# Signalling of the layer-norm outputs between VectorE, ScalarE, Pool and TensorE: the `ln_normed` and `rstd_sign` semaphores and the counts awaited on them

A Trainium2 kernel in raw Bass, reviewed for correctness before it was run.

## The reference

~~~python
import numpy as np
import jax
import jax.numpy as jnp
def _softmax(x, axis=-1):
    return jax.nn.softmax(x, axis=axis)
def _gelu(x):
    return jax.nn.gelu(x, approximate=True)
def _silu(x):
    return jax.nn.silu(x)
def _sigmoid(x):
    return jax.nn.sigmoid(x)
def _layernorm(x, axis=-1, eps=1e-05):
    m = jnp.mean(x, axis=axis, keepdims=True)
    v = jnp.var(x, axis=axis, keepdims=True)
    return (x - m) / jnp.sqrt(v + eps)
def _scatter_add(tgt, idx, src, axis=0):
    return tgt.at[idx].add(src)
def _segment_sum(src, seg, n):
    return jax.ops.segment_sum(src, seg, n)
kernel_name = 'mk_flamingo_gated_d2_seqx_r8_64de3c'
def setup_inputs(seed: int=0):
    np.random.seed(seed)
    _w = jnp.asarray
    def _rec_inputs():
        import jax
        import jax.numpy as jnp
        _rk = jax.random.key(seed)
        x = -0.0005207 + 1.001 * jax.random.normal(jax.random.fold_in(_rk, 1), (2, 256, 128), jnp.float32)
        _lenS = 256 - jax.random.randint(jax.random.fold_in(_rk, 7), (2,), 0, max(1, 256 // 4) + 1, jnp.int32)
        _lenS2 = 512 - jax.random.randint(jax.random.fold_in(_rk, 8), (2,), 0, max(1, 512 // 4) + 1, jnp.int32)
        _ctx_1024P = jax.random.normal(jax.random.fold_in(_rk, 11), (2, 16, 128), jnp.float32)
        _ctx_1024c = jax.random.dirichlet(jax.random.fold_in(_rk, 511), 0.3 * jnp.ones((16,), jnp.float32), (2, 512))
        _ctx_1024t = jnp.einsum('bsk,bkd->bsd', _ctx_1024c, _ctx_1024P)
        _ctx_1024t = _ctx_1024t * jax.lax.rsqrt(jnp.mean(jnp.square(_ctx_1024t)) + 1e-12) * 0.953939
        ctx_1024 = 2.81802e-05 + 1.00001 * (_ctx_1024t + 0.3 * jax.random.normal(jax.random.fold_in(_rk, 611), (2, 512, 128), jnp.float32))
        _g = jax.random.normal(jax.random.fold_in(_rk, 9001), (2, 2), jnp.float32)
        _g = jnp.sign(_g) * jnp.maximum(jnp.abs(_g), 1.0) + (_g == 0) * 1.0
        g_xattn = _g[0]
        g_ffn = _g[1]
        return (x, ctx_1024, g_xattn, g_ffn)
    x, ctx_1024, g_xattn, g_ffn = _rec_inputs()
    def _L0_xattn_setup():
        import jax, jax.numpy as jnp
        import numpy as np
        E = 128
        H = 16
        D = E // H
        key = jax.random.key(seed)
        ks = jax.random.split(key, 12)
        B, Tq, Tk = (2, 128, 1024)
        s = 0.02
        return {'hidden_states': jax.random.normal(ks[0], (B, Tq, E), jnp.float32), 'key_value_states': jax.random.normal(ks[1], (B, Tk, E), jnp.float32), 'Wq': jax.random.normal(ks[2], (E, E), jnp.float32) * s, 'bq': jnp.zeros((E,), jnp.float32), 'Wk': jax.random.normal(ks[3], (E, E), jnp.float32) * s, 'bk': jnp.zeros((E,), jnp.float32), 'Wv': jax.random.normal(ks[4], (E, E), jnp.float32) * s, 'bv': jnp.zeros((E,), jnp.float32), 'Wo': jax.random.normal(ks[5], (E, E), jnp.float32) * s, 'bo': jnp.zeros((E,), jnp.float32), 'stride': 16}
    _L0_xattn_all = _L0_xattn_setup()
    _L0_xattn_in = {k: v for k, v in _L0_xattn_all.items() if k in ('Wq', 'bq', 'Wk', 'bk', 'Wv', 'bv', 'Wo', 'bo')}
    del _L0_xattn_all
    def _L0_ffn_setup():
        import jax, jax.numpy as jnp
        import numpy as np
        B, S, D = (4, 512, 128)
        DD = 4 * D
        N_EXPERTS = 8
        CAPACITY = 1.0
        LN_EPS = 1e-05
        key = jax.random.key(seed)
        ks = jax.random.split(key, 8)
        s1 = 1.0 / np.sqrt(D)
        s2 = 1.0 / np.sqrt(DD)
        return {'x': jax.random.normal(ks[0], (B, S, D), jnp.float32), 'gate_w': jax.random.normal(ks[1], (N_EXPERTS, D), jnp.float32) * 0.02, 'ln_w': jnp.ones((D,), jnp.float32), 'ln_b': jnp.zeros((D,), jnp.float32), 'fc1s': jax.random.normal(ks[2], (N_EXPERTS, DD, D), jnp.float32) * s1, 'b1s': jax.random.normal(ks[3], (N_EXPERTS, DD), jnp.float32) * s1, 'fc2s': jax.random.normal(ks[4], (N_EXPERTS, D, DD), jnp.float32) * s2, 'b2s': jax.random.normal(ks[5], (N_EXPERTS, D), jnp.float32) * s2}
    _L0_ffn_all = _L0_ffn_setup()
    _L0_ffn_in = {k: v for k, v in _L0_ffn_all.items() if k in ('gate_w', 'ln_w', 'ln_b', 'fc1s', 'b1s', 'fc2s', 'b2s')}
    del _L0_ffn_all
    def _L1_xattn_setup():
        import jax, jax.numpy as jnp
        import numpy as np
        NUM_HEADS = 16
        D_MODEL = 128
        D_K = D_MODEL // NUM_HEADS
        def _split_heads(x):
            B, S, _ = x.shape
            return x.reshape(B, S, NUM_HEADS, D_K).transpose(0, 2, 1, 3)
        key = jax.random.key(seed)
        ks = jax.random.split(key, 11)
        B, S, D = (1, 512, D_MODEL)
        scale = 1.0 / np.sqrt(D)
        return {'Q': jax.random.normal(ks[0], (B, S, D), jnp.float32), 'K': jax.random.normal(ks[1], (B, S, D), jnp.float32), 'V': jax.random.normal(ks[2], (B, S, D), jnp.float32), 'W_Q': jax.random.normal(ks[3], (D, D), jnp.float32) * scale, 'b_Q': jax.random.normal(ks[4], (D,), jnp.float32) * 0.02, 'W_K': jax.random.normal(ks[5], (D, D), jnp.float32) * scale, 'b_K': jax.random.normal(ks[6], (D,), jnp.float32) * 0.02, 'W_V': jax.random.normal(ks[7], (D, D), jnp.float32) * scale, 'b_V': jax.random.normal(ks[8], (D,), jnp.float32) * 0.02, 'W_O': jax.random.normal(ks[9], (D, D), jnp.float32) * scale, 'b_O': jax.random.normal(ks[10], (D,), jnp.float32) * 0.02}
    _L1_xattn_all = _L1_xattn_setup()
    _L1_xattn_in = {k: v for k, v in _L1_xattn_all.items() if k in ('W_Q', 'b_Q', 'W_K', 'b_K', 'W_V', 'b_V', 'W_O', 'b_O')}
    del _L1_xattn_all
    def _L1_ffn_setup():
        import jax, jax.numpy as jnp
        import numpy as np
        B, S, H = (2, 256, 128)
        N, F, SF, K = (16, 128, 512, 1)
        key = jax.random.key(seed)
        ks = jax.random.split(key, 7)
        std = 0.02
        return {'hidden_states': jax.random.normal(ks[0], (B, S, H), dtype=jnp.float32), 'router_w': jax.random.normal(ks[1], (N, H), dtype=jnp.float32) * std, 'gate_up_proj': jax.random.normal(ks[2], (N, H, 2 * F), dtype=jnp.float32) * std, 'down_proj': jax.random.normal(ks[3], (N, F, H), dtype=jnp.float32) * std, 'shared_gate_w': jax.random.normal(ks[4], (SF, H), dtype=jnp.float32) * std, 'shared_up_w': jax.random.normal(ks[5], (SF, H), dtype=jnp.float32) * std, 'shared_down_w': jax.random.normal(ks[6], (H, SF), dtype=jnp.float32) * std}
    _L1_ffn_all = _L1_ffn_setup()
    _L1_ffn_in = {k: v for k, v in _L1_ffn_all.items() if k in ('router_w', 'gate_up_proj', 'down_proj', 'shared_gate_w', 'shared_up_w', 'shared_down_w')}
    del _L1_ffn_all
    return {'x': x, 'ctx_1024': ctx_1024, 'g_xattn': g_xattn, 'g_ffn': g_ffn, 'L0_xattn_Wq': _L0_xattn_in['Wq'], 'L0_xattn_bq': _L0_xattn_in['bq'], 'L0_xattn_Wk': _L0_xattn_in['Wk'], 'L0_xattn_bk': _L0_xattn_in['bk'], 'L0_xattn_Wv': _L0_xattn_in['Wv'], 'L0_xattn_bv': _L0_xattn_in['bv'], 'L0_xattn_Wo': _L0_xattn_in['Wo'], 'L0_xattn_bo': _L0_xattn_in['bo'], 'L0_ffn_gate_w': _L0_ffn_in['gate_w'], 'L0_ffn_ln_w': _L0_ffn_in['ln_w'], 'L0_ffn_ln_b': _L0_ffn_in['ln_b'], 'L0_ffn_fc1s': _L0_ffn_in['fc1s'], 'L0_ffn_b1s': _L0_ffn_in['b1s'], 'L0_ffn_fc2s': _L0_ffn_in['fc2s'], 'L0_ffn_b2s': _L0_ffn_in['b2s'], 'L1_xattn_W_Q': _L1_xattn_in['W_Q'], 'L1_xattn_b_Q': _L1_xattn_in['b_Q'], 'L1_xattn_W_K': _L1_xattn_in['W_K'], 'L1_xattn_b_K': _L1_xattn_in['b_K'], 'L1_xattn_W_V': _L1_xattn_in['W_V'], 'L1_xattn_b_V': _L1_xattn_in['b_V'], 'L1_xattn_W_O': _L1_xattn_in['W_O'], 'L1_xattn_b_O': _L1_xattn_in['b_O'], 'L1_ffn_router_w': _L1_ffn_in['router_w'], 'L1_ffn_gate_up_proj': _L1_ffn_in['gate_up_proj'], 'L1_ffn_down_proj': _L1_ffn_in['down_proj'], 'L1_ffn_shared_gate_w': _L1_ffn_in['shared_gate_w'], 'L1_ffn_shared_up_w': _L1_ffn_in['shared_up_w'], 'L1_ffn_shared_down_w': _L1_ffn_in['shared_down_w']}
def reference(x, ctx_1024, g_xattn, g_ffn, L0_xattn_Wq, L0_xattn_bq, L0_xattn_Wk, L0_xattn_bk, L0_xattn_Wv, L0_xattn_bv, L0_xattn_Wo, L0_xattn_bo, L0_ffn_gate_w, L0_ffn_ln_w, L0_ffn_ln_b, L0_ffn_fc1s, L0_ffn_b1s, L0_ffn_fc2s, L0_ffn_b2s, L1_xattn_W_Q, L1_xattn_b_Q, L1_xattn_W_K, L1_xattn_b_K, L1_xattn_W_V, L1_xattn_b_V, L1_xattn_W_O, L1_xattn_b_O, L1_ffn_router_w, L1_ffn_gate_up_proj, L1_ffn_down_proj, L1_ffn_shared_gate_w, L1_ffn_shared_up_w, L1_ffn_shared_down_w):
    import jax
    import jax.numpy as jnp
    def _L0_xattn_ref(hidden_states, key_value_states, Wq, bq, Wk, bk, Wv, bv, Wo, bo, stride):
        import jax, jax.numpy as jnp
        import numpy as np
        E = 128
        H = 16
        D = E // H
        B, Tq, _ = hidden_states.shape
        Tk = key_value_states.shape[1]
        scaling = D ** (-0.5)
        Q = (hidden_states @ Wq.T + bq).reshape(B, Tq, H, D).transpose(0, 2, 1, 3)
        K = (key_value_states @ Wk.T + bk).reshape(B, Tk, H, D).transpose(0, 2, 1, 3)
        V = (key_value_states @ Wv.T + bv).reshape(B, Tk, H, D).transpose(0, 2, 1, 3)
        m = Tk // stride
        idx = jnp.arange(H)[:, None] + stride * jnp.arange(m)[None, :]
        gather = idx[None, :, :, None]
        Kg = jnp.take_along_axis(K, gather, axis=2)
        Vg = jnp.take_along_axis(V, gather, axis=2)
        scores = jnp.einsum('bhqd,bhkd->bhqk', Q, Kg) * scaling
        attn = jax.nn.softmax(scores, axis=-1)
        out = jnp.einsum('bhqk,bhkd->bhqd', attn, Vg)
        out = out.transpose(0, 2, 1, 3).reshape(B, Tq, E)
        return out @ Wo.T + bo
    def _L0_ffn_ref(x, gate_w, ln_w, ln_b, fc1s, b1s, fc2s, b2s):
        import jax, jax.numpy as jnp
        import numpy as np
        B, S, D = (4, 512, 128)
        DD = 4 * D
        N_EXPERTS = 8
        CAPACITY = 1.0
        LN_EPS = 1e-05
        og_shape = x.shape
        d = og_shape[-1]
        xf = x.reshape(-1, d)
        bs = xf.shape[0]
        n = gate_w.shape[0]
        k = int(bs * CAPACITY) // n
        scores = jax.nn.softmax(xf @ gate_w.T, axis=-1)
        vals, idx = jax.lax.top_k(scores.T, k)
        kept_w = vals.T
        kept_idx = idx.T
        flat_idx = kept_idx.reshape(-1)
        y = xf[flat_idx].reshape(k, n, d)
        mu = y.mean(-1, keepdims=True)
        var = ((y - mu) ** 2).mean(-1, keepdims=True)
        y = (y - mu) * jax.lax.rsqrt(var + LN_EPS) * ln_w + ln_b
        h = jnp.einsum('knd,nfd->knf', y, fc1s) + b1s
        h = jax.nn.gelu(h, approximate=True)
        out = jnp.einsum('knf,ndf->knd', h, fc2s) + b2s
        out = out * kept_w[..., None]
        xf = xf.at[flat_idx].add(out.reshape(k * n, d))
        return xf.reshape(og_shape)
    def _L1_xattn_ref(Q, K, V, W_Q, b_Q, W_K, b_K, W_V, b_V, W_O, b_O):
        import jax, jax.numpy as jnp
        import numpy as np
        NUM_HEADS = 16
        D_MODEL = 128
        D_K = D_MODEL // NUM_HEADS
        def _split_heads(x):
            B, S, _ = x.shape
            return x.reshape(B, S, NUM_HEADS, D_K).transpose(0, 2, 1, 3)
        q = _split_heads(Q @ W_Q + b_Q)
        k = _split_heads(K @ W_K + b_K)
        v = _split_heads(V @ W_V + b_V)
        inv_sqrt_dk = jnp.asarray(1.0 / np.sqrt(D_K), q.dtype)
        scores = jnp.einsum('bhqd,bhkd->bhqk', q, k) * inv_sqrt_dk
        weights = jax.nn.softmax(scores, axis=-1)
        out = jnp.einsum('bhqk,bhkd->bhqd', weights, v)
        B, _, S, _ = out.shape
        combined = out.transpose(0, 2, 1, 3).reshape(B, S, D_MODEL)
        return combined @ W_O + b_O
    def _L1_ffn_ref(hidden_states, router_w, gate_up_proj, down_proj, shared_gate_w, shared_up_w, shared_down_w):
        import jax, jax.numpy as jnp
        import numpy as np
        B, S, H = (2, 256, 128)
        N, F, SF, K = (16, 128, 512, 1)
        b, s, h = hidden_states.shape
        hidden = hidden_states.reshape(-1, h)
        t = hidden.shape[0]
        logits = hidden @ router_w.T
        top_vals, top_idx = jax.lax.top_k(logits, K)
        scores = jnp.full_like(logits, -jnp.inf)
        scores = scores.at[jnp.arange(t)[:, None], top_idx].set(top_vals)
        scores = jax.nn.sigmoid(scores.astype(jnp.float32)).astype(hidden.dtype)
        routed_in = hidden[None, :, :] * scores.T[:, :, None]
        gate_up = jnp.einsum('nth,nhf->ntf', routed_in, gate_up_proj)
        gate, up = jnp.split(gate_up, 2, axis=-1)
        routed_out = jnp.einsum('ntf,nfh->nth', up * jax.nn.silu(gate), down_proj)
        expert_sum = routed_out.sum(axis=0)
        shared = jax.nn.silu(hidden @ shared_gate_w.T) * (hidden @ shared_up_w.T) @ shared_down_w.T
        return (shared + expert_sum).reshape(b, s, h)
    x = x + jnp.tanh(g_xattn[0]) * _L0_xattn_ref(_layernorm(x, axis=-1), ctx_1024, L0_xattn_Wq, L0_xattn_bq, L0_xattn_Wk, L0_xattn_bk, L0_xattn_Wv, L0_xattn_bv, L0_xattn_Wo, L0_xattn_bo, 16)
    x = x + jnp.tanh(g_ffn[0]) * _L0_ffn_ref(_layernorm(x, axis=-1), L0_ffn_gate_w, L0_ffn_ln_w, L0_ffn_ln_b, L0_ffn_fc1s, L0_ffn_b1s, L0_ffn_fc2s, L0_ffn_b2s)
    x = x + jnp.tanh(g_xattn[1]) * _L1_xattn_ref(_layernorm(x, axis=-1), ctx_1024, ctx_1024, L1_xattn_W_Q, L1_xattn_b_Q, L1_xattn_W_K, L1_xattn_b_K, L1_xattn_W_V, L1_xattn_b_V, L1_xattn_W_O, L1_xattn_b_O)
    x = x + jnp.tanh(g_ffn[1]) * _L1_ffn_ref(_layernorm(x, axis=-1), L1_ffn_router_w, L1_ffn_gate_up_proj, L1_ffn_down_proj, L1_ffn_shared_gate_w, L1_ffn_shared_up_w, L1_ffn_shared_down_w)
    return x
_drawn_inputs = setup_inputs
def setup_inputs(seed=0):
    import zlib
    import numpy as np
    out = dict(_drawn_inputs(seed))
    spreads = {'g_ffn': (-1.0, 0.6),
     'L0_xattn_bq': (0.0, 0.8),
     'L0_xattn_bk': (0.0, 0.8),
     'L0_xattn_bv': (0.0, 0.325),
     'L0_xattn_bo': (0.0, 0.1),
     'L0_ffn_ln_w': (1.0, 0.2),
     'L0_ffn_ln_b': (0.0, 0.368)}
    factors = {'L0_xattn_Wq': 8.0,
     'L0_xattn_Wk': 7.183,
     'L0_ffn_b1s': 2.738,
     'L0_ffn_b2s': 3.642,
     'L1_xattn_b_Q': 7.489,
     'L1_xattn_b_K': 8.0,
     'L1_ffn_router_w': 8.0,
     'L1_ffn_gate_up_proj': 8.0,
     'L1_ffn_down_proj': 8.0,
     'L1_ffn_shared_gate_w': 3.152,
     'L1_ffn_shared_up_w': 3.308,
     'L1_ffn_shared_down_w': 3.287}
    for name, (base, spread) in spreads.items():
        noise = np.random.default_rng([zlib.crc32(name.encode()), seed]).standard_normal(out[name].shape)
        drawn = base * np.exp(spread * noise) if base else spread * noise
        out[name] = jnp.asarray(drawn.astype(out[name].dtype))
    for name, factor in factors.items():
        out[name] = (out[name] * factor).astype(out[name].dtype)
    return out
~~~

## The kernel before

This version failed with a semaphore race:

~~~text
SemaphoreRace: Activation (I-5707) increments semaphore 255:ln_normed from 6 to 7 and is not ordered after DVE (I-6078)'s wait for it >= 5, which can be met by DVE (I-6074) (incremented it to 5) and also by this update: on hardware the wait may pass after either.
~~~

Parts that the change does not touch are left out, as marked.

~~~python
from contextlib import ExitStack
import concourse.bass as bass
from concourse import mybir
P = 128
D = 128
NB = 2
SQ = 256
SK = 512
T = NB * SQ
NT = T // P
KC = SK // P
H = 16
DH = D // H
EPS = 1e-5
INV_E = 0.36787944117144233
SCALE = DH ** -0.5
E0 = 8
CAP0 = T // E0
FF0 = 512
FC0 = FF0 // P
PR0 = E0 * CAP0 // P
HE = 2 * E0
HT = T // 2
E1 = 16
F1 = 128
WIN = 128
LAST = T - WIN
PLACES = T + WIN
WIDE = PLACES + WIN
PC1 = PLACES // P
MORE = T // WIN
SF = 512
SFC = SF // P
TERMS = [(i, j) for i in range(3) for j in range(3)]
NROW = len(TERMS) * DH
GH = 4
ZROW = 64
MROW = 96
KROWS = MROW + 2 * GH
HPE = 8
NG = H // GH
UNITS = NB * NG
C_VEC = 0
V_BQ, V_BK, V_BV, V_LNW, V_LNB, V_BQ1, V_BK1, V_BV1 = range(8)
C_B1 = 8
C_GATE = C_B1 + E0 * FC0
C_ROUT = C_GATE + E0
C_END = C_ROUT + E1
K_ID = 0
K_HE = K_ID + P
K_HS = K_HE + H
K_RANK = K_HS + H
K_WSEL = K_RANK + E1
K_TRI = K_WSEL + PR0 * 3 * E0
K_IOTA = K_TRI + P
K_ONE = K_IOTA + CAP0
K_END = K_ONE + P
LN_ORDER = [0, 1, 4, 2, 3]
def ln_done(k, i):
    return LN_ORDER.index(k) * NT + i + 1
ALU = mybir.AluOpType
ACT = mybir.ActivationFunctionType
AX_X = mybir.AxisListType.X
# ... lines 64 to 67 left out
def build(nc, x, small, consts, selq, onerows, gates, rows, ctxT, w0, w1, fc1T, fc2, b2, shGU, shD, gateup, down, kscr, qscr, out):
    with ExitStack() as ctx:
        def sb(name, shape, dt=F32):
            return ctx.enter_context(nc.sbuf_tensor(name, shape, dt))
        def sem(name):
            return ctx.enter_context(nc.semaphore(name))
        bank = ctx.enter_context(nc.psum_tensor("bank", [P, 8, 512], F32))
        krows = kscr.rearrange("p k s -> (p k) s").rearrange("(j d h) s -> j d h s", j=3, d=DH)
        qrows = nc.dram_tensor("q_rows", (3, DH, H, SQ), BF16).ap()
# ... lines 77 to 216 left out
        L = {n: sem("load_" + n) for n in ("x", "small", "const", "const_b", "gates", "rows", "ctx", "selq", "selq_up", "w0", "ctx_b", "w1", "fc1", "fc2",
                                           "b2", "sh", "gu", "down")}
        S = {n: sem(n) for n in (
# ... lines 220 to 224 left out
            "yT_ps", "yT_sb", "kept_ps", "kept_sb", "b2w_sb", "fc1_ps", "hid_sb", "hidg_sb", "fc2_ps", "moe0_sb",
            "sc_ps", "xg_sb", "k1_ps", "v1_ps", "turned_sign", "k1_sb", "k1_hi", "k1_rest", "k1_mid", "va1_zero", "va1_sb", "rstd_sign", "k3_sb",
            "kpack_in", "nT2_ps", "nT2_sb", "q1_ps", "q1_sb", "q3_sb", "ring_full",
            "ring_free", "minus_max_set", "mrow_ps", "mrow_sb", "kpack_zero", "qpack_zero", "qp_ps", "qpack_sb", "scr_out", "scr_out_b",
# ... lines 229 to 233 left out
        LN_MV = sem("ln_meanvar")
        LN_RS = sem("ln_rstd")
        RES = sem("residual")
        LN_N = sem("ln_normed")
        FIRSTB = [6, 2, 3, 4]
        PACKB = [None, None, 2, 3, 4, 5, 2, 3]
        TAILT, TAILO = 7, (6, 7)
        SHB = [[2, 3, 4, 5], [0, 1, 2, 3]]
        SELB = [(4, 0), (4, 1), (6, 1), (7, 1), (7, 0)]
        SUMB = 5
        FINB = [2, 3, 6, 7]
        LGB = [1, 6]
        SCB = [6, 7, 0, 1]
# ... lines 247 to 279 left out
        def _(pool):
# ... lines 281 to 322 left out
            pool.wait_ge(LN_RS, ln_done(1, NT - 1))
            pool.tensor_scalar(minus_rstd[:], rstd[:, 1, :], -1.0, None, ALU.mult).then_inc(S["rstd_sign"], 1)
            for i in (0, 2):
                ln_rstd(4, i)
# ... lines 327 to 414 left out
        def _(pe):
# ... lines 416 to 422 left out
            def normed0_turned(i):
                pe.wait_ge(LN_N, 0 * NT + i + 1)
                transpose(bank[:, 4 + i, 0:P], normed[0][:, i, :]).then_inc(S["nT0_ps"], 1)
            def keys0(b):
# ... lines 427 to 540 left out
                return ins
            pe.wait_ge(S["consts_bf"], 4)
            pe.wait_ge(S["above_sb"], 1)
            count_before(7, above, E0)
            pe.wait_ge(S["equal_sb"], 1)
            count_before(7, equal, E0, NT * E0, above).then_inc(S["cum0_ps"], 1)
            keep_running(7, 4)
            pe.wait_ge(S["yn_p1"], 1)
            pe.wait_ge(S["yn_p2"], 1)
            pe.wait_ge(S["yn_p3"], 1)
            for i in range(NT):
                pe.wait_ge(S["sel0_sb"], i + 1)
                for part in range(3):
                    ins = mm(bank[:, 4, :], yn3[:, part, i, :], sel0[:, i, :, :],
                             start=i == 0 and part == 0, stop=i == NT - 1 and part == 2)
            ins.then_inc(S["yT_ps"], 1)
            pe.wait_ge(S["score3_sb"], 1)
            for c in range(PR0):
                for i in range(NT):
                    ins = mm(bank[:, 5, c * 3 * E0:(c + 1) * 3 * E0], sel0[:, i, 2 * c:2 * c + 2, :],
                             score3[:, i % 2 * 2 + i // 2, :, :], start=i == 0, stop=i == NT - 1)
            ins.then_inc(S["kept_ps"], 1)
            pe.wait_ge(S["k1_sb"], NB)
            pe.wait_ge(S["va1_sb"], NB * KC)
            for i in range(NT):
                for c in range(PR0):
                    ins = pe.transpose(bank[:, c, 0:T // 2].bitcast(BF16)[:, i * P:(i + 1) * P],
                                       sel0[:, i, 2 * c:2 * c + 2, :], ident_bf[:])
                ins.then_inc(S["sel0T_ps"], 1)
            pe.wait_ge(S["yT_sb"], 1)
            pe.wait_ge(L["fc1"], 16)
            for c in range(PR0):
                if c == 2:
                    pe.wait_ge(S["sel0T_sb"], PR0)
                for e in (2 * c, 2 * c + 1):
                    for f in range(FC0):
                        o = (e % 2 * FC0 + f) * CAP0
                        ins = mm(bank[:, SCB[c], o:o + CAP0], fc1T_sb[:, e, f * P:(f + 1) * P],
                                 yT[:, e * CAP0:(e + 1) * CAP0])
                ins.then_inc(S["fc1_ps"], 1)
            pe.wait_ge(L["fc2"], 16)
            for c in range(PR0):
                pe.wait_ge(S["hidg_sb"], c + 1)
                if c == 3:
                    pe.wait_ge(S["kept_sb"], 1)
                for f in range(FC0):
                    for u in range(2):
                        ins = mm(bank[u * CAP0:(u + 1) * CAP0, 2 + c, 0:D], hidg[:, c, u, f, :],
                                 fc2_sb[:, 2 * c + u, f, :], start=f == 0, stop=f == FC0 - 1)
                ins.then_inc(S["fc2_ps"], 1)
            pe.wait_ge(S["moe0_sb"], PR0)
            for i in range(NT):
                for c in range(PR0):
                    ins = mm(bank[:, SCB[i], 0:D], sel0T[:, c, i * P:(i + 1) * P], moe0[:, c, :],
                             start=c == 0, stop=c == PR0 - 1)
                ins.then_inc(S["sc_ps"], 1)
            def normed2_turned(i, at_bank, col):
                pe.wait_ge(LN_N, 2 * NT + i + 1)
                return transpose(bank[:, at_bank, col:col + P], normed[2][:, i, :])
            keep_running(4, 5)
            for i in range(2):
                normed2_turned(i, 2 + i, 0).then_inc(S["nT2_ps"], 1)
            for i in range(2):
                pe.wait_ge(S["nT2_sb"], i + 1)
                mm(bank[:, SCB[i], 0:P], w1_sb[:, 0, :], normedT[2][:, i, :]).then_inc(S["q1_ps"], 1)
            keep_running(3, 5)
            pe.wait_ge(S["q1_sb"], 2)
            pe.wait_ge(L["selq"], 16)
            pe.wait_ge(L["selq_up"], 32)
            ring = [0]
            def next_ring():
                n = ring[0]
                ring[0] += 1
                before = [k for k in range(n) if RING_BANK[k] == RING_BANK[n]]
                if not before:
                    pass
                elif RING[before[-1]][0] == "max":
                    pe.wait_ge(S["mrow_sb"], RING[before[-1]][1] + 1)
                else:
                    pe.wait_ge(S["ring_free"], READ[before[-1]])
                return RING_BANK[n]
            def pack_part(h, part, at_bank, col):
                pick = selq_bf if h < HPE else selq_up
                return mm(bank[0:NROW, at_bank, col:col + SQ], pick[:, part, h % HPE, :], q3[:, part, 0:SQ],
                          start=part == 0, stop=part == 2)
            def pack_q(pair):
                if PACKB[pair] == 5:
                    pe.wait_ge(S["q1_sb"], NT)
                elif pair - 4 >= 2:
                    pe.wait_ge(S["qpack_sb"], 2 * (pair - 4) + 2)
                else:
                    pe.wait_ge(S["qpack_sb"], FIRSTB.index(PACKB[pair]) + 1)
                for h in (2 * pair, 2 * pair + 1):
                    for part in range(3):
                        ins = pack_part(h, part, PACKB[pair], (h % 2) * SQ)
                ins.then_inc(S["qp_ps"], 2)
            def raw_scores(u, j, qt):
                b, g = divmod(u, NG)
                h = g * GH + j
                r = next_ring()
                mm(bank[:, r, :], qpack[0:NROW, b, h, qt * P:(qt + 1) * P], kpack[0:NROW, h, b * SK:(b + 1) * SK])\
                    .then_inc(S["ring_full"], 1)
            def max_rows(u):
                r = next_ring()
                pe.wait_ge(S["minus_max_set"], u + 1)
                for qt in range(2):
                    ins = mm(bank[MROW:KROWS, r, qt * P:(qt + 1) * P],
                             minus_max[:, u % 2, qt, :, :].rearrange("p k j -> p (k j)"), ident_bf[:])
                ins.then_inc(S["mrow_ps"], 1)
            def scores(u, j):
                b, g = divmod(u, NG)
                h = g * GH + j
                n = u * GH + j
                if n >= 2:
                    pe.wait_ge(S["probs1_sb"], n - 1)
# ... lines 656 to 685 left out
                if k == 1:
                    ins.then_inc(S["shg_ps"], 1)
            def logits1(i):
                pe.wait_ge(S["nT3_sb"], i + 1)
                mm(bank[:, LGB[i // 2], i * E1:(i + 1) * E1], normedT[3][:, i, :], small_sb[:, C_ROUT:C_ROUT + E1])\
                    .then_inc(S["lg1_ps"], 1)
            for part in range(3):
                pe.wait_ge(S["q3_sb"], part + 1)
                for h in range(GH):
                    ins = pack_part(h, part, FIRSTB[h], 0)
                    if part == 2:
                        ins.then_inc(S["qp_ps"], 1)
            pe.wait_ge(S["kpack_in"], 16 * (3 + GH))
            for s in range(UNITS + 3):
                for j in range(GH):
                    if s < NG:
                        pe.wait_ge(S["qpack_sb"], s * GH + j + 1)
                    elif (s, j) == (NG, 0):
                        pe.wait_ge(S["qpack1_in"], 16 * len(TERMS))
                    if s < UNITS:
                        raw_scores(s, j, 0)
                    u, turn = divmod(s * GH + j - SCORE_LAG, GH)
                    if 0 <= u < UNITS:
                        scores(u, turn)
                    if s < UNITS:
                        raw_scores(s, j, 1)
                    if j == VALUE_SLOT and 0 <= s - 3 < UNITS:
                        weighted(s - 3)
                        if s - 3 == UNITS - 1:
                            pe.wait_ge(L["sh"], 32)
                            pe.wait_ge(S["nT3_sb"], 2)
                            shared_gate_up(0, 0, 0)
                    if j == MAX_SLOT and 0 <= s - 1 < UNITS:
                        max_rows(s - 1)
                    if j == OUT_SLOT and 0 <= s - 3 < UNITS:
                        out_rows(s - 3)
                        if s - 3 == UNITS - 1:
                            shared_gate_up(0, 0, 1)
                    if (s, j) == (0, 0):
                        for i in (2, 3):
                            normed2_turned(i, 5, (i - 2) * P).then_inc(S["nT2_ps"], 1)
                    if (s, j) == (0, 1):
                        pe.wait_ge(S["nT2_sb"], NT)
                        mm(bank[:, 5, 0:SQ], w1_sb[:, 0, :], normedT[2][:, 2:4, :].rearrange("p i t -> p (i t)"))\
                            .then_inc(S["q1_ps"], 2)
                    if 2 + s * GH + j < H // 2:
                        pack_q(2 + s * GH + j)
                    if (s, j) == FIRST_ATT:
                        pe.wait_ge(S["ring_free"], READ[SPARE_FROM])
                        for i in range(2):
                            transpose(bank[:, 1, i * P:(i + 1) * P], att[1][:, i, :, :]).then_inc(S["attT1_ps"], 1)
                    if (s, j) == FIRST_OUT:
                        pe.wait_ge(S["attT1_sb"], 2)
                        for i in range(2):
                            mm(bank[:, 1, (2 + i) * P:(3 + i) * P], attT[1][:, i, :], w1_sb[:, 3, :]).then_inc(S["o1_ps"], 1)
                    if (s, j) == FIRST_NORM:
                        for i in range(2):
                            pe.wait_ge(LN_N, 3 * NT + i + 1)
                            transpose(bank[:, 1, i * P:(i + 1) * P], normed[3][:, i, :]).then_inc(S["nT3_ps"], 1)
            pe.wait_ge(S["ring_free"], READ[-1])
            for i in (2, 3):
                transpose(bank[:, TAILT, (i - 2) * P:(i - 1) * P], att[1][:, i, :, :]).then_inc(S["attT1_ps"], 1)
            shared_gate_up(1, 0, 0)
            pe.wait_ge(S["attT1_sb"], NT)
            for i in (2, 3):
                mm(bank[:, TAILO[i - 2], P:2 * P], attT[1][:, i, :], w1_sb[:, 3, :]).then_inc(S["o1_ps"], 1)
            for i in range(2):
                logits1(i)
            shared_gate_up(1, 0, 1)
            for f in (2, 3):
                for k in range(2):
                    shared_gate_up(f, 0, k)
            for i in (2, 3):
                pe.wait_ge(LN_N, 3 * NT + i + 1)
                transpose(bank[:, TAILT, (i - 2) * P:(i - 1) * P], normed[3][:, i, :]).then_inc(S["nT3_ps"], 1)
            for i in (2, 3):
                logits1(i)
            gate_ps, up_ps, down_ps = (bank[:, b:b + 2, :].rearrange("p b n -> p (b n)") for b in (0, 6, 2))
            def no_window(at_bank):
                for w, n in ((0, T), (1, WIDE - T)):
                    mm(bank[:, at_bank + w, 0:n], zeros_bf[:], selq_bf[:].rearrange("p k h r -> p (k h r)")[:, 0:n])
            def gate_up(e, at):
                for k, o in ((0, gate_ps), (1, up_ps)):
                    ins = mm(o[:, bass.ds(at, WIN)], gateup_sb[:, e, k * F1:(k + 1) * F1], zT[:, bass.ds(at, WIN)])
                return ins
            def project(e, at):
                return mm(down_ps[:, bass.ds(at, WIN)], down_sb[:, e, :], hid1[:, bass.ds(at, WIN)])
            def shared_down(i):
                for f in range(SFC):
                    ins = mm(bank[:, SUMB, i * P:(i + 1) * P], shh[:, f, i * P:(i + 1) * P], shD_sb[:, f, :],
                             start=f == 0, stop=f == SFC - 1)
                return ins
            def routed(over):
                def general(one):
                    for e in range(E1):
                        for k in range(MORE):
                            n = e * MORE + k
                            one(e, pe.value_load(general_int[0:1, n:n + 1], min_val=0, max_val=PLACES))
                pe.wait_ge(S["zn_p3"], 2)
                gathered(5, 0, slice(0, T), 2).then_inc(S["zT_ps"], 1)
                pe.wait_ge(S["shh_sb"], SFC + 1)
                for part in range(3):
                    ins = gathered(0, 0, slice(T, PLACES), part)
                ins.then_inc(S["zT_ps"], 1)
                pe.wait_ge(S["shh_sb"], 2 * SFC)
                no_window(2)
                pe.wait_ge(S["sel1T_sb"], PC1)
                pe.wait_ge(L["gu"], 32)
                pe.wait_ge(S["zT_sb"], 2)
                pe.wait_ge(S["iota_places_set"], 2)
                for e in range(E1 - 1):
                    gate_up(e, first[e])
                if over:
                    pe.wait_ge(S["general_set"], 1)
                    general(gate_up)
                gate_up(E1 - 1, first[E1 - 1]).then_inc(S["gu_ps"], 1)
                shared_down(0)
                shared_down(1)
                pe.wait_ge(L["down"], 16)
                pe.wait_ge(S["hid1_sb"], 1)
                for e in range(E1 - 1):
                    project(e, first[e])
                if over:
                    general(project)
                project(E1 - 1, first[E1 - 1]).then_inc(S["down_ps"], 1)
                shared_down(2)
                pe.wait_ge(S["moe1T_sb"], 1)
                for c in range(PC1):
                    ins = transpose(bank[:, c // KC, (c % KC) * P:(c % KC + 1) * P], moe1T[:, c * P:(c + 1) * P])
                ins.then_inc(S["moe1_ps"], 1)
                shared_down(3).then_inc(S["shd_ps"], 1)
# ... lines 817 to 855 left out
            _, (large, *first) = nc.values_load_multi_w_load_instructions(
                starts_int[0:1, :], engines=[mybir.EngineType.PE], min_val=0, max_val=PLACES,
                skip_runtime_bounds_check_because="counts of at most T tokens, and starts of at most T moved by at most WIN")
            with pe.If(large <= WIN):
                routed(False)
            with pe.Else():
                routed(True)
        @block.scalar
        def _(act):
            act.dma_start(const_sb[:, 0:K_RANK], consts[:, 0:K_RANK]).then_inc(L["const"], 16)
            act.dma_start(w0_sb[:], w0).then_inc(L["w0"], 16)
            act.wait_ge(L["gates"], 16)
            act.activation(tanhg[:], gates_sb[:], ACT.Tanh).then_inc(S["tanh_done"], 1)
            def copies(ps, sbs, dst, src):
                for i in range(NT):
                    act.wait_ge(S[ps], i + 1)
                    act.copy(dst(i), src(i)).then_inc(S[sbs], 1)
            act.wait_ge(L["small"], 16)
            copies("nT0_ps", "nT0_sb", lambda i: normedT[0][:, i, :], lambda i: bank[:, 4 + i, 0:P])
            for i in range(NT):
                act.wait_ge(S["q0_ps"], i + 1)
                act.activation(q0T[:, i, :], bank[:, 2 + i % 2, 0:P], ACT.Identity, bias=vec(V_BQ)).then_inc(S["q0_sb"], 1)
            for i in range(NT):
                act.wait_ge(S["shift0"], i + 1)
                act.activation(probs0[:, i, :], shifted[:, i, :], ACT.Exp, scale=SCALE).then_inc(S["probs0_sb"], 1)
                if i == 0:
                    act.wait_ge(S["bias_ps"], 1)
                    act.copy(bias[:, 0, :], bank[:, 0, 0:D]).then_inc(S["bias_sb"], 1)
                else:
                    act.wait_ge(S["p0T_ps"], i)
                    act.copy(probs0T[:, i - 1, :], bank[:, i - 1, :]).then_inc(S["p0T_sb"], 1)
            act.wait_ge(S["p0T_ps"], NT)
            act.copy(probs0T[:, NT - 1, :], bank[:, NT - 1, :]).then_inc(S["p0T_sb"], 1)
            copies("attT0_ps", "attT0_sb", lambda i: attT[0][:, i, :], lambda i: bank[:, i, 0:P])
            def centred(i):
                act.wait_ge(LN_MV, ln_done(1, i))
                act.activation(minus_centred[:, i, :], res[0][:, i, :], ACT.Identity, scale=-1.0, bias=meanvar[:, 1, i, 0:1])\
                    .then_inc(S["turned_sign"], 1)
            def centred_turned(i):
                act.wait_ge(S["nT1_ps"], i + 1)
                act.copy(normedT[1][:, i, :], bank[:, 2 + i, 0:P]).then_inc(S["nT1_sb"], 1)
            centred(0)
            centred(1)
            centred(2)
            centred_turned(0)
            centred_turned(1)
            centred(3)
            centred_turned(2)
            centred_turned(3)
            for b in range(NB):
                act.wait_ge(S["k1_ps"], b + 1)
                act.activation(k1[:, b * SK:(b + 1) * SK], bank[:, b, :], ACT.Identity, bias=vec(V_BK1))\
                    .then_inc(S["k1_sb"], 1)
                if b == 0:
                    act.wait_ge(S["rstd_sign"], 1)
                    for i in (2, 3):
                        act.activation(normed[1][:, i, :], minus_centred[:, i, :], ACT.Identity, scale=minus_rstd[:, i:i + 1])\
                            .then_inc(LN_N, 1)
                    act.wait_ge(S["sh0"], 1)
                    act.activation(ex[:], ex[:], ACT.Exp).then_inc(S["ex0"], 1)
            for b in range(NB):
                act.wait_ge(S["k1_sb"], b + 1)
                act.copy(k3[:, 0, b * SK:(b + 1) * SK], k1[:, b * SK:(b + 1) * SK]).then_inc(S["k1_hi"], 1)
            act.wait_ge(L["const"], 16)
            act.wait_ge(L["const_b"], 16)
            act.copy(tri_bf[:], const_sb[:, K_TRI:K_TRI + P]).then_inc(S["consts_bf"], 1)
            act.copy(ones_bf[:], const_sb[:, K_ONE:K_ONE + P]).then_inc(S["consts_bf"], 1)
            act.copy(ident_bf[:], ident).then_inc(S["consts_bf"], 1)
            act.copy(iota_bf[:], const_sb[:, K_IOTA:K_IOTA + CAP0]).then_inc(S["consts_bf"], 1)
            act.wait_ge(S["k1_rest"], 1)
            for b in range(NB):
                act.copy(k3[:, 1, b * SK:(b + 1) * SK], k1r[:, b * SK:(b + 1) * SK]).then_inc(S["k1_mid"], 1)
            act.wait_ge(S["va1_zero"], 2)
            for c in range(NB * KC):
                act.wait_ge(S["v1_ps"], KC * (c // KC + 1))
                act.copy(va1[:, c, :, 0:DH], bank[:, 2 + c // KC, (c % KC) * P:(c % KC + 1) * P]
                         .rearrange("p (h d) -> p h d", d=DH)).then_inc(S["va1_sb"], 1)
            act.wait_ge(S["bias_ps"], 2)
            act.copy(bias[:, 1, :], bank[:, 6, 0:D]).then_inc(S["bias_sb"], 1)
            act.wait_ge(S["yn_sb"], NT)
            act.copy(yn3[:, 0, :, :], yn[:]).then_inc(S["yn_p1"], 1)
            act.wait_ge(S["yn_r1"], 1)
            act.copy(yn3[:, 1, :, :], ynr[:]).then_inc(S["yn_p2"], 1)
            act.wait_ge(S["sel0T_ps"], NT)
            for c in range(PR0):
                act.copy(sel0T[:, c, :], bank[:, c, 0:T // 2].bitcast(BF16)).then_inc(S["sel0T_sb"], 1)
            for c in range(PR0):
                act.wait_ge(S["hid_sb"], c + 1)
                act.activation(hidg[:, c, :, :, :], hid[:, c, :, :, :], ACT.Gelu_apprx_tanh).then_inc(S["hidg_sb"], 1)
            for half in range(2):
                act.wait_ge(S["fc2_ps"], 2 * (half + 1))
                act.dma_start(gateup_sb[:, half * E0:(half + 1) * E0, :], gateup[:, half * E0:(half + 1) * E0, :])\
                    .then_inc(L["gu"], 16)
            for i in range(2):
                act.wait_ge(S["nT2_ps"], i + 1)
                act.copy(normedT[2][:, i, :], bank[:, 2 + i, 0:P]).then_inc(S["nT2_sb"], 1)
            act.wait_ge(S["qpack_zero"], 1)
            def pack_head(h):
                act.wait_ge(S["qp_ps"], h + 1)
                act.copy(qpack[0:NROW, 0, h, :], bank[0:NROW, FIRSTB[h], 0:SQ]).then_inc(S["qpack_sb"], 1)
            def pack(pair):
                act.wait_ge(S["qp_ps"], 2 * pair + 2)
                act.copy(qpack[0:NROW, 0, 2 * pair:2 * pair + 2, :],
                         bank[0:NROW, PACKB[pair], :].rearrange("p (h t) -> p h t", h=2)).then_inc(S["qpack_sb"], 2)
            act.activation(sig[:, 0, :], gates_sb[:], ACT.Exp)
            for h in range(GH):
                pack_head(h)
            act.wait_ge(S["nT2_ps"], NT)
            act.copy(normedT[2][:, 2:4, :].rearrange("p i t -> p (i t)"), bank[:, 5, 0:SQ]).then_inc(S["nT2_sb"], 2)
            for s in range(UNITS + 3):
                for j in range(GH):
                    if j == VALUE_SLOT + 1 and 0 <= s - 3 < UNITS:
                        u = s - 3
                        act.wait_ge(S["pv1_ps"], u + 1)
                        if u >= 2:
# ... lines 971 to 1045 left out
        def _(dve):
# ... lines 1047 to 1053 left out
                dve.bn_aggr(meanvar[:, k, i, :], stats[:, k, i, :]).then_inc(LN_MV, 1)
            def ln_apply(k, i):
                dve.wait_ge(LN_RS, ln_done(k, i))
                dve.tensor_scalar(normed[k][:, i, :], ln_in[k][:, i, :], meanvar[:, k, i, 0:1], rstd[:, k, i:i + 1],
                                  ALU.subtract, ALU.mult).then_inc(LN_N, 1)
            dve.wait_ge(L["x"], 16)
            for i in range(NT):
                ln_stats(0, i, x_sb[:, i, :])
            for i in range(NT):
                ln_apply(0, i)
            dve.wait_ge(L["const"], 16)
            he = const_sb[:, K_HE:K_HE + H]
            hs = const_sb[:, K_HS:K_HS + H]
            dve.tensor_copy(va0[:, :, :, DH:DH + 1],
                            hs.unsqueeze(1).unsqueeze(3).to_broadcast([P, NB * KC, H, 1]))
            dve.wait_ge(L["small"], 16)
            for b in range(NB):
                dve.wait_ge(S["k0_ps"], b + 1)
                dve.scalar_tensor_tensor(
                    out=k0[:, b, :].rearrange("p (j h) -> p j h", h=H),
                    in0=bank[:, b, :].rearrange("p (j h) -> p j h", h=H), scalar=vec(V_BK),
                    in1=he.unsqueeze(1).to_broadcast([P, SK // H, H]), op0=ALU.add, op1=ALU.mult)\
                    .then_inc(S["k0_sb"], 1)
            for l, v in ((0, V_BV), (1, V_BV1)):
                dve.tensor_copy(bvcol[:, l, :], vec(v).to_broadcast([P, P])).then_inc(S["bvcol_set"], 1)
            def masked_v(b):
                dve.wait_ge(S["v0_ps"], (b + 1) * KC)
                for c in range(b * KC, (b + 1) * KC):
                    dve.tensor_tensor(va0[:, c, :, 0:DH],
                                      bank[:, 2 + b, (c % KC) * P:(c % KC + 1) * P].rearrange("p (h d) -> p h d", d=DH),
                                      hs.unsqueeze(2).to_broadcast([P, H, DH]), ALU.mult).then_inc(S["va0_sb"], 1)
            for i in range(NT):
                dve.wait_ge(S["sc0_ps"], i + 1)
                s_v = bank[:, 4 + i, :].rearrange("p (j h) -> p j h", h=H)
                link(dve.tensor_reduce(mx0[:, i, :], bank[:, 4 + i, :].rearrange("p (j h) -> p h j", h=H), AX_X, ALU.max))
                dve.tensor_tensor(shifted[:, i, :].rearrange("p (j h) -> p j h", h=H), s_v,
                                  mx0[:, i, :].unsqueeze(1).to_broadcast([P, SK // H, H]), ALU.subtract)\
                    .then_inc(S["shift0"], 1)
                if i >= 2:
                    masked_v(i - 2)
            for i in range(NT):
                dve.wait_ge(S["pv0_ps"], i + 1)
                pv = bank[:, 4 + i, 0:H * (DH + 1)].rearrange("p (h d) -> p h d", d=DH + 1)
                link(dve.reciprocal(rden0[:, i, :].unsqueeze(2), pv[:, :, DH:DH + 1]))
                dve.tensor_tensor(att[0][:, i, :, :], pv[:, :, 0:DH],
                                  rden0[:, i, :].unsqueeze(2).to_broadcast([P, H, DH]), ALU.mult).then_inc(S["att0"], 1)
            for i in range(NT):
                dve.wait_ge(S["o0_ps"], i + 1)
                dve.wait_ge(S["xb"], i + 1)
                dve.scalar_tensor_tensor(out=res[0][:, i, :], in0=bank[:, 4 + i, 0:D], scalar=tanhg[:, 0:1],
                                         in1=xb_sb[:, i, :], op0=ALU.mult, op1=ALU.add).then_inc(RES, 1)
                dve.wait_ge(RES, 0 * NT + i + 1)
                ln_stats(1, i, res[0][:, i, :])
            def stats_again(i):
                dve.wait_ge(LN_N, 1 * NT + i + 1)
                ln_stats(4, i, normed[1][:, i, :])
            def stats_of_normed(i):
                dve.wait_ge(LN_N, 1 * NT + i + 1)
                link(dve.bn_stats(stats[:, 4, i, :], normed[1][:, i, :]))
            def aggregate_normed(i):
                dve.bn_aggr(meanvar[:, 4, i, :], stats[:, 4, i, :]).then_inc(LN_MV, 1)
            ln_apply(1, 0)
            ln_apply(1, 1)
            stats_again(0)
            stats_again(1)
            dve.wait_ge(S["lg0_ps"], NT)
            dve.wait_ge(LN_RS, ln_done(1, NT - 1))
            lg = bank[:, 6, 0:NT * E0].rearrange("p (i e) -> p i e", e=E0)
            link(dve.scalar_tensor_tensor(out=ex[:], in0=lg, scalar=-1.0,
                                          in1=rstd[:, 1, :].unsqueeze(2).to_broadcast([P, NT, E0]), op0=ALU.mult, op1=ALU.mult))
            link(dve.tensor_reduce(mxe[:], ex[:], AX_X, ALU.max))
            dve.tensor_tensor(ex[:], ex[:], mxe[:].unsqueeze(2).to_broadcast([P, NT, E0]), ALU.subtract).then_inc(S["sh0"], 1)
            stats_of_normed(2)
            dve.wait_ge(S["ex0"], 1)
            link(dve.tensor_reduce(sme[:], ex[:], AX_X, ALU.add))
            link(dve.reciprocal(sme[:], sme[:]))
            dve.tensor_tensor(score[:].rearrange("p (a h) e -> p h a e", h=2), ex[:].rearrange("p (h a) e -> p h a e", h=2),
                              sme[:].rearrange("p (h a) -> p h a", h=2).unsqueeze(3).to_broadcast([P, 2, NT // 2, E0]),
                              ALU.mult).then_inc(S["score_sb"], 1)
            aggregate_normed(2)
            stats_of_normed(3)
            aggregate_normed(3)
            dve.wait_ge(S["scT_ps"], 1)
            link(dve.tensor_copy(scoreT, bank[0:HE, 5, 0:HT]))
            dve.wait_ge(S["top_zero"], 1)
            src = scoreT
            for r in range(CAP0 // 8):
                link(dve.max(top[0:HE, 8 * r:8 * (r + 1)], src))
                if r + 1 < CAP0 // 8:
                    link(dve.match_replace(work[:, r % 2, :], top[0:HE, 8 * r:8 * (r + 1)], src, -1.0))
                    src = work[:, r % 2, :]
            link(dve.stream_shuffle(other[:], top[:], [(p + E0) % HE if p < HE else p for p in range(32)]))
            link(dve.tensor_tensor(pairmax[:], top[0:HE, :], other[0:HE, ::-1], ALU.max))
            link(dve.tensor_reduce(edge[:], pairmax[:], AX_X, ALU.min))
            score_ps = bank[0:HE, 5, 0:HT]
            link(dve.tensor_scalar(atleast[:], score_ps, edge[:], None, ALU.is_ge))
            dve.scalar_tensor_tensor(out=gradeT[:], in0=score_ps, scalar=edge[:], in1=atleast[:],
                                     op0=ALU.is_gt, op1=ALU.add).then_inc(S["gradeT_sb"], 1)
            dve.wait_ge(S["grade_ps"], 1)
            grade = bank[:, 6, 0:NT * E0].rearrange("p (i h e) -> p h i e", h=2, e=E0)
            dve.tensor_scalar(above[:].rearrange("p (h i) e -> p h i e", h=2), grade, 2.0, None, ALU.is_equal)\
                .then_inc(S["above_sb"], 1)
            dve.tensor_scalar(equal[:].rearrange("p (h i) e -> p h i e", h=2), grade, 1.0, None, ALU.is_equal)\
                .then_inc(S["equal_sb"], 1)
            dve.wait_ge(S["equal_sb"], 1)
            dve.wait_ge(S["cum0_ps"], 1)
            def places_before(k):
                return bank[:, 7, k * NT * E0:(k + 1) * NT * E0].rearrange("p (i e) -> p i e", e=E0)
            link(dve.scalar_tensor_tensor(out=slot_a[:], in0=places_before(0), scalar=1.0, in1=above[:],
                                          op0=ALU.add, op1=ALU.mult))
            link(dve.scalar_tensor_tensor(out=slot_e[:], in0=places_before(1), scalar=1.0, in1=equal[:],
                                          op0=ALU.add, op1=ALU.mult))
            link(dve.tensor_tensor(slot0[:], slot_a[:], slot_e[:], ALU.add))
            dve.wait_ge(S["consts_bf"], 4)
            for i in range(NT):
# ... lines 1169 to 1349 left out
SCORE_LAG = 2 * GH - 1
VALUE_SLOT, MAX_SLOT, OUT_SLOT = 1, 1, 3
# ... lines 1352 to 1362 left out
RING = ring_items()
RING_BANK = [(7, 0, 1)[n % 3] for n in range(len(RING))]
LAST_SCORE = RING.index(("score", UNITS - 1, GH - 1, 1))
SPARE_FROM = max(n for n in range(LAST_SCORE + 1) if RING_BANK[n] == 1)
RING_BANK[LAST_SCORE + 1:] = [(7, 0)[n % 2] for n in range(len(RING) - LAST_SCORE - 1)]
FIRST_ATT, FIRST_OUT, FIRST_NORM = (UNITS, 1), (UNITS, 3), (UNITS + 1, 3)
READ = [sum(it[0] != "max" for it in RING[:n + 1]) for n in range(len(RING))]
MAXED = [READ[RING.index(("score", u, GH - 1, 1))] for u in range(UNITS)]
OUT_ITEM = [READ[RING.index(("out", u))] for u in range(UNITS)]
def kernel(**a):
# ... lines 1373 to 1389 left out
    consts = np.concatenate(
        [np.eye(P, dtype=f32), (p[:, None] // DH == heads).astype(f32), (p[:, None] % H == heads).astype(f32),
         np.tile(np.arange(E1, 0, -1, dtype=f32), (P, 1)), wsel.reshape(P, -1),
         (p[:, None] < p[None, :]).astype(f32), np.tile(np.arange(1, CAP0 + 1, dtype=f32), (P, 1)),
# ... lines 1394 to 1400 left out
    arrays = {
        "x": tiles, "small": small, "consts": consts, "selq": selq, "onerows": np.ones((2, H, NB * SK), mybir.dt.np(BF16)),
        "gates": np.tile(np.concatenate([a["g_xattn"], a["g_ffn"]]), (P, 1)),
# ... lines 1404 to 1417 left out
    for name, v in arrays.items():
        feed[f"in_{name}"] = np.ascontiguousarray(v)
        aps[name] = nc.dram_tensor(f"in_{name}", v.shape, mybir.dt.from_np(v.dtype), kind="ExternalInput").ap()
    kscr = nc.dram_tensor("k_parts", (P, 3, NB * SK), BF16).ap()
    qscr = nc.dram_tensor("q_parts", ((H - HPE) * DH, 3, T), BF16).ap()
    out = nc.dram_tensor("out", (P, NT, D), F32, kind="ExternalOutput").ap()
# ... lines 1424 to 1428 left out
~~~

## The change

Two of the four tiles of `normed[1]` are written by ScalarE and the other two by VectorE, and both engines used to count on `LN_N`. The change leaves `LN_N` to VectorE alone and has ScalarE report its two tiles on `S["rstd_sign"]`, which Pool has already raised to 1. VectorE's statistics of tiles 2 and 3 wait on that semaphore, and TensorE's later waits on `LN_N` drop by the two increments that moved away.

~~~diff
--- before.py
+++ after.py
@@ -594,9 +594,9 @@
                     ins = mm(bank[:, SCB[i], 0:D], sel0T[:, c, i * P:(i + 1) * P], moe0[:, c, :],
                              start=c == 0, stop=c == PR0 - 1)
                 ins.then_inc(S["sc_ps"], 1)
             def normed2_turned(i, at_bank, col):
-                pe.wait_ge(LN_N, 2 * NT + i + 1)
+                pe.wait_ge(LN_N, 2 * NT - 2 + i + 1)
                 return transpose(bank[:, at_bank, col:col + P], normed[2][:, i, :])
             keep_running(4, 5)
             for i in range(2):
                 normed2_turned(i, 2 + i, 0).then_inc(S["nT2_ps"], 1)
@@ -739,9 +739,9 @@
                         for i in range(2):
                             mm(bank[:, 1, (2 + i) * P:(3 + i) * P], attT[1][:, i, :], w1_sb[:, 3, :]).then_inc(S["o1_ps"], 1)
                     if (s, j) == FIRST_NORM:
                         for i in range(2):
-                            pe.wait_ge(LN_N, 3 * NT + i + 1)
+                            pe.wait_ge(LN_N, 3 * NT - 2 + i + 1)
                             transpose(bank[:, 1, i * P:(i + 1) * P], normed[3][:, i, :]).then_inc(S["nT3_ps"], 1)
             pe.wait_ge(S["ring_free"], READ[-1])
             for i in (2, 3):
                 transpose(bank[:, TAILT, (i - 2) * P:(i - 1) * P], att[1][:, i, :, :]).then_inc(S["attT1_ps"], 1)
@@ -755,9 +755,9 @@
             for f in (2, 3):
                 for k in range(2):
                     shared_gate_up(f, 0, k)
             for i in (2, 3):
-                pe.wait_ge(LN_N, 3 * NT + i + 1)
+                pe.wait_ge(LN_N, 3 * NT - 2 + i + 1)
                 transpose(bank[:, TAILT, (i - 2) * P:(i - 1) * P], normed[3][:, i, :]).then_inc(S["nT3_ps"], 1)
             for i in (2, 3):
                 logits1(i)
             gate_ps, up_ps, down_ps = (bank[:, b:b + 2, :].rearrange("p b n -> p (b n)") for b in (0, 6, 2))
@@ -909,9 +909,9 @@
                 if b == 0:
                     act.wait_ge(S["rstd_sign"], 1)
                     for i in (2, 3):
                         act.activation(normed[1][:, i, :], minus_centred[:, i, :], ACT.Identity, scale=minus_rstd[:, i:i + 1])\
-                            .then_inc(LN_N, 1)
+                            .then_inc(S["rstd_sign"], 1)
                     act.wait_ge(S["sh0"], 1)
                     act.activation(ex[:], ex[:], ACT.Exp).then_inc(S["ex0"], 1)
             for b in range(NB):
                 act.wait_ge(S["k1_sb"], b + 1)
@@ -1107,9 +1107,9 @@
             def stats_again(i):
                 dve.wait_ge(LN_N, 1 * NT + i + 1)
                 ln_stats(4, i, normed[1][:, i, :])
             def stats_of_normed(i):
-                dve.wait_ge(LN_N, 1 * NT + i + 1)
+                dve.wait_ge(S["rstd_sign"], i)
                 link(dve.bn_stats(stats[:, 4, i, :], normed[1][:, i, :]))
             def aggregate_normed(i):
                 dve.bn_aggr(meanvar[:, 4, i, :], stats[:, 4, i, :]).then_inc(LN_MV, 1)
             ln_apply(1, 0)
~~~

## The check

The check is the build for the chip, then a run in the instruction-level simulator with its race detector on. The run must end, and the outputs must be finite and agree with the reference within bounds. The ways it can end:

A. it passes
B. a data race: two accesses to the same memory (SBUF, PSUM or DRAM) that nothing orders, a PSUM bank conflict among them
C. a semaphore race: a wait that different increments can meet, or an increment or clear that is not ordered with a wait and can change what the wait sees
D. deadlock or hang: instructions wait on each other for ever, whether the build finds the cycle, the simulator stops, or the run times out
E. NaN or inf turns up in an output or on the way
F. wrong values: finite, but they differ from the reference by more than the check allows
G. a read of memory that was never written or still holds another tile's data, or an access out of bounds
H. the build refuses the kernel: no space, an operand or instruction that the hardware rules do not allow, or a check of the builder such as low-precision accumulation
I. the chip stops the program with an error

## The review, before the run

**Writers of `LN_N`.** The increments shown now come only from `ln_apply` on VectorE.
- `ln_apply(0, i)` gives 1 to 4.
- `ln_apply(1, 0)` and `ln_apply(1, 1)` give 5 and 6.
- Layer 2 then gives 7 to 10, and layer 3 gives 11 to 14.

**Waiters on `LN_N`.**
- `normed0_turned` waits for 1 to 4.
- `stats_again(0)` and `stats_again(1)` wait for `1 * NT + i + 1`, which is 5 and 6.
- `normed2_turned` waits for `2 * NT - 2 + i + 1`, which is 7 to 10.
- The layer-3 transposes wait for `3 * NT - 2 + i + 1`: 11 and 12 at `FIRST_NORM`, 13 and 14 in the tail.

Each wait equals the count at which its tile is finished. With one in-order engine incrementing, no other engine's update can meet VectorE's wait for 5. That removes the reported race.

**`rstd_sign`.** Pool's `minus_rstd` instruction takes it from 0 to 1. ScalarE executes `act.wait_ge(S["rstd_sign"], 1)` and only then increments, to 2 after tile 2 and to 3 after tile 3. `stats_of_normed(i)` waits for `i`, that is 2 and 3.
- ScalarE's wait for 1 can be met only by Pool, because ScalarE's own increments follow that wait in its program.
- The wait for 2 needs ScalarE's first increment, which is ordered after Pool's.
- The increment to 3 follows the increment to 2 on the same engine, so it cannot stand in for it. This is the same producer pattern as `copies(...)`.

**Data behind the waits.**
- `normed[1][:, 2:4, :]` is written by ScalarE and read by VectorE's `bn_stats` behind counts 2 and 3.
- Readers that wait on the later `LN_MV` counts inherit this order, since `aggregate_normed` follows those waits on VectorE.
- `minus_rstd` is written by Pool after `LN_RS` reaches 8 and is read by ScalarE after `rstd_sign` reaches 1.
- `minus_centred` is written and read on ScalarE. Between the two stands `centred_turned(3)`, which waits for `nT1_ps` at 4. TensorE can raise that only after transposing all four `minus_centred` tiles, so the same-engine read is covered, provided the omitted transposes wait on `turned_sign`.

**Deadlock.**
- VectorE stops in `stats_of_normed(2)` before waiting for `ex0`. ScalarE writes both normed tiles before it waits for `sh0`, and VectorE has already raised `sh0`, so there is no cycle there.
- ScalarE needs `k1_ps` at 1 first. The K projection depends on context and weights and has no reason to need the layer-4 statistics.
- Pool raises `rstd_sign` before `ln_rstd(4, i)`, so it does not wait on the new edge.
- An unchanged wait for 7 or 8 on `LN_N` meant for `normed[1]` would now be met only by layer 2 and could hang. None is visible.

**Other counts.** `LN_MV` still goes 9, 10, 11, 12 for layer 4 in tile order, all from VectorE. `LN_RS` is untouched.

**Numerics.** `(mean - x) * (-rstd)` equals `(x - mean) * rstd`, and the change does not touch the arithmetic. There is no new tile, bank, shape or dtype, so the build and uninitialised reads are as before.

**Least trusted place.** The least trust goes to the omitted Pool code that reads `normed[1]` for `yn` and the residual. It must get tiles 2 and 3 through `LN_MV`, `LN_RS` or VectorE's own order and not through an old `LN_N` count. The previous run also stopped at ScalarE's first increment of `LN_N`, so what follows it has not been shown to run with this arrangement.

Chances: A 80%, B 4%, C 6%, D 4%, E 1%, F 3%, G 1%, H 0.5%, I 0.5%.

Forecast: A

## The result

The version passed the check.

## Why

The version before the change settles the cause. Its report says that Activation "increments semaphore 255:ln_normed from 6 to 7" without being ordered after VectorE's "wait for it >= 5". Two engines counted on `LN_N`, and ScalarE's increment was not ordered after VectorE's wait.

Just before its increments ScalarE waited for `k1_ps` at 1 and `rstd_sign` at 1. In the printed lines Pool raises `rstd_sign` after `LN_RS` covers layer 1, without waiting for `ln_apply(1, 0)` or `ln_apply(1, 1)`. A ScalarE increment could therefore have brought the count to 5 and released `stats_again(0)`. That count would have said nothing about tile 0 of `normed[1]`.

**One counter, one engine.** In the printed code, only `ln_apply` now increments `LN_N`. VectorE's order gives 1 to 4 for layer 0, and 5 and 6 for tiles 0 and 1 of layer 1. `stats_again(i)` still waits for `1 * NT + i + 1`, which is 5 and 6. No other engine's increment shown can meet that wait.

**The lowered waits.** With two fewer increments, layer 2 takes 7 to 10 and layer 3 takes 11 to 14. TensorE waits for `2 * NT - 2 + i + 1` and `3 * NT - 2 + i + 1`, which give the same numbers. The layer-3 waits stand in two places, `FIRST_NORM` and the tail, and both were changed. Had the tail kept its old number, it would have waited for 15 and 16 against a total of 14, and TensorE would have hung (not run).

**The shared `rstd_sign`.** This semaphore now has two incrementing engines, Pool and ScalarE, yet it does not repeat the fault. ScalarE executes `act.wait_ge(S["rstd_sign"], 1)` before either of its own `.then_inc(S["rstd_sign"], 1)`. Pool's increment to 1 is therefore ordered before ScalarE's increments to 2 and 3.

- ScalarE's wait can be met only by Pool.
- VectorE's wait for 2 is met by ScalarE's increment after tile 2, and its wait for 3 by the one after tile 3.

If ScalarE counted there without first waiting for Pool, the increments of the two engines would be unordered, as they were on `LN_N` (not run).

**The index.** `dve.wait_ge(S["rstd_sign"], i)` is called with `i` equal to 2 and 3. The tile number is also the count only because Pool adds one and the first ScalarE tile is tile 2. With `i - 1`, Pool's increment alone would let `bn_stats` read tile 2 while ScalarE may still be writing it, which is a data race (not run).

**No cycle.** VectorE raises `sh0` and then stops in `stats_of_normed(2)`. ScalarE writes both tiles before it waits for `sh0`, and VectorE waits for `ex0` only after `stats_of_normed(2)`. Pool raises `rstd_sign` before `ln_rstd(4, i)`. In the printed lines, neither ScalarE nor Pool needs VectorE to pass the new wait before its own increment. ScalarE's earlier wait for `k1_ps` is met by TensorE code that is left out.

**What stays open.** The calls of `ln_apply` for layers 2 and 3, the other readers of `normed[1]` and most of Pool's program are left out above. The pass shows no disagreement with the new counts in that run. It does not show by which line each of them is ordered.

## On a chip

No run on a chip is shown, so agreement of the values on silicon is open. The Trainium skill's page "VectorE: DVE Perf Modes" says that on trn2 a same-engine read after write can return stale data without a semaphore or an instruction between. The changed VectorE reads of `normed[1]` take tiles that ScalarE wrote and stand behind `rstd_sign`; the same-engine reads of tiles 0 and 1 in `stats_again` stand behind `LN_N`. The left-out lines cannot be judged for this.

## The review in hindsight

The forecast was right. The deciding step was to list every increment of each semaphore by engine and to compare the totals with the waits: `LN_N` runs from 1 to 14 from VectorE alone, and each TensorE wait equals the count at which its tile is finished.

The second decisive step was not to stop at the fact that `rstd_sign` has two incrementing engines. The review noted that ScalarE's increments follow its own wait for 1, so Pool's increment always comes first. That separates the new arrangement from the one that failed.

Several points rested on code that is left out, among them the `ln_apply` calls of layers 2 and 3, the waits of the transposes on `turned_sign`, and two more. One is that the K projection does not need the layer-4 statistics. The other is that the omitted readers of `normed[1]` use no old `LN_N` count. The review named the second as its least trusted place, and the pass is consistent with both.

## What to carry to other kernels

When increments move from one semaphore to another, recount every later wait on the old one, in every place that waits: two fewer increments means each later threshold falls by two. For a counter that two engines raise and that is awaited below its total, check that the increments of the two are ordered, for instance because the second engine waits for the first engine's full count before it adds its own, and the first adds nothing afterwards. Where nothing orders the two engines' increments, either one can meet a threshold, as the earlier run reported.
